# A change to a kernel

A Trainium2 kernel in raw Bass. Each change is traced through the code before it is run; then its result is given, and at the end why.

## The inputs

From the reference program:

~~~python
kernel_name = 'mk_decoder_postln_d1_seqx_r4_be1f2b'
~~~

The reference program's inputs, by name, type and shape:

~~~text
x: float32 [16, 128, 256]
ctx_1024: float32 [16, 128, 256]
L0_attn_Wq: float32 [256, 256]
L0_attn_bq: float32 [256]
L0_attn_Wk: float32 [256, 256]
L0_attn_bk: float32 [256]
L0_attn_Wv: float32 [256, 256]
L0_attn_bv: float32 [256]
L0_attn_Wo: float32 [256, 256]
L0_attn_bo: float32 [256]
L0_attn_ln_g: float32 [256]
L0_attn_ln_b: float32 [256]
L0_xattn_Wq: float32 [256, 256]
L0_xattn_bq: float32 [256]
L0_xattn_Wk: float32 [256, 256]
L0_xattn_bk: float32 [256]
L0_xattn_Wv: float32 [256, 256]
L0_xattn_bv: float32 [256]
L0_xattn_Wo: float32 [256, 256]
L0_xattn_bo: float32 [256]
L0_ffn_wg1: float32 [256, 64]
L0_ffn_bg1: float32 [64]
L0_ffn_wg2: float32 [64, 8]
L0_ffn_w_in: float32 [8, 256, 512]
L0_ffn_w_out: float32 [8, 512, 256]
~~~

## The kernel

This version passes the check below. Parts that the changes do not touch are left out, as marked.

~~~python
from contextlib import ExitStack
import numpy as np
import concourse.bass as bass
from concourse import mybir
f32 = mybir.dt.float32
f16 = mybir.dt.float16
bf16 = mybir.dt.bfloat16
ACT = mybir.ActivationFunctionType
ALU = mybir.AluOpType
AX = mybir.AxisListType
NB, S, D = 16, 128, 256
NH, DH = 16, 16
NE, HID, G = 8, 512, 64
P = 128
KC = D // P
# ... lines 16 to 19 left out
GT = 2
EARLY = 12
HALVES = 2
TW = HALVES * P
MAXT = (2 * NB * S + NE * (TW - 1)) // TW
NX = 8
MAXC = -(-MAXT * HALVES // NB) * NB
# ... lines 27 to 31 left out
FO, FQ2, FO2, NFL = 0, 256, 512, 768
SO, SK2, SO2 = 768, 1280, 1792
RQV, RO, RV2, RO2, NROW = 0, 512, 768, 1024, 1280
VK, VK2, VQ2, VG, VB, NVEC = 0, 2, 4, 6, 8, 10
def decoder_layer(nc, x, ctx, wpack, rows, vecs, wg1, bg1, wg2, w_in, w_out, out):
# ... lines 37 to 39 left out
    with es:
# ... lines 41 to 44 left out
        def sem(name):
            return es.enter_context(nc.semaphore(name))
        ident = sb("ident", [P, P])
        identb = sb("identb", [P, P], bf16)
        blockmask = sb("blockmask", [P, P])
        mask2 = sb("mask2", [P, 2])
        bq2m = sb("bq2m", [P, 2, KC])
        pick = sb("pick", [P, 4, P], bf16)
        onesq = sb("onesq", [P, 2, 32])
        mean = sb("mean", [P, P])
        neghalf = sb("neghalf", [P, NB])
        rowb = sb("rowb", [P, NROW])
        vec = sb("vec", [P, NVEC])
        bv2 = sb("bv2", [P, KC])
        weights = sb("weights", [P, 4096])
        wh = weights[:, 0:KC * NHL // 2].bitcast(f16).rearrange("p (k n) -> p k n", k=KC)
        wl = weights[:, KC * NHL // 2:KC * NHL].bitcast(f16).rearrange("p (k n) -> p k n", k=KC)
        wf = weights[:, KC * NHL:KC * (NHL + NFL)].rearrange("p (k n) -> p k n", k=KC)
# ... lines 63 to 65 left out
        XCTh = pair("XCTh", [P, 2 * KC, P], f16)
        XCTl = pair("XCTl", [P, 2 * KC, P], f16)
        XB = pair("XB", [P, D])
        QV = pair("QV", [P, 2 * D])
        qmax = pair("qmax", [P, NH])
        QS = pair("QS", [P, D])
        QE = pair("QE", [P, D])
        qsum = pair("qsum", [P, NH])
        qrec = pair("qrec", [P, NH])
        kmax = pair("kmax", [P, KC])
# ... lines 76 to 78 left out
        krec = pair("krec", [P, KC])
        QKT = pair("QKT", [P, 2 * KC, P])
        ST = pair("ST", [P, KC, P])
        OT = pair("OT", [P, KC, P])
# ... lines 83 to 86 left out
        R = pair("R", [P, 2, D])
        R1, R2 = ([r[:, k, :] for r in R] for k in range(2))
        X1 = pair("X1", [P, D])
        X1T = pair("X1T", [P, KC, P])
        K2 = pair("K2", [P, KC, P])
        V2 = pair("V2", [P, NH, 32])
# ... lines 93 to 100 left out
        NT = pair("NT", [P, 2, KC, P])
        O2T = [t[:, 0, :, :] for t in NT]
        X2 = pair("X2", [P, D])
        X2T = pair("X2T", [P, KC, P])
        rows_all = sb("rows_all", [P, NB, D])
        EX = [rows_all[:, 8 * p:8 * p + 8, :].rearrange("q b d -> q (b d)")
# ... lines 107 to 116 left out
        GG = scratch[0:G, 0:NB * P]
# ... lines 118 to 136 left out
        before = sb("before", [P, P], f16)
# ... lines 138 to 177 left out
        HOT = [weights[:, 1024 * k:1024 * k + 1024].bitcast(f16).rearrange("p (b t) -> p b t", b=NB) for k in range(2)]
        COLS, ONEHOT = (weights[:, 2048 + 1024 * n:2048 + 1024 * n + NB * MAXC].bitcast(f16)
# ... lines 180 to 188 left out
        bank = [es.enter_context(nc.psum_tensor(f"bank{i}", [P, 512], f32)) for i in range(8)]
        def chunks(t, n, w=P):
            return t[:, 0:n * w].rearrange("p (c w) -> p c w", c=n)
# ... lines 192 to 197 stand in the diff
        s_wo_fold, s_mean_ps, s_wo_mid = sem("s_wo_fold"), sem("s_mean_ps"), sem("s_wo_mid")
        s_wsp_h, s_wsp_l = sem("s_wsp_h"), sem("s_wsp_l")
# ... lines 200 to 202 left out
        s_qv_ps, s_k_ps, s_qv_sb, s_qmax = sem("s_qv_ps"), sem("s_k_ps"), sem("s_qv_sb"), sem("s_qmax")
        s_qs, s_qe, s_qsum, s_qrec, s_qn = sem("s_qs"), sem("s_qe"), sem("s_qsum"), sem("s_qrec"), sem("s_qn")
        s_km, s_knb, s_ke, s_krec = sem("s_km"), sem("s_knb"), sem("s_ke"), sem("s_krec")
        s_qk_ps, s_qkT, s_st_ps, s_st = sem("s_qk_ps"), sem("s_qkT"), sem("s_st_ps"), sem("s_st")
# ... lines 207 to 237 left out
        B_XC, B_QV, B_KK, B_QK, B_ST, B_O, B_S0, B_AO, B_X1, B_KV = 4, 0, 7, 0, 1, 3, 4, 6, 3, 2
        B_Q2, B_Q2B, B_MT, B_PV, B_AO2, B_X2, B_GH, B_BO2, B_FOLD = 5, 0, 5, 7, 1, 0, 6, 5, 6
        NAT_BANK, SC_BANK = (0, 7, 6, 5), (2, 1, 4, 3)
        B_LG, B_LG3, B_PL, B_PL3, B_TAB, B_GATE = 2, 5, 3, 4, 6, 4
        def past(row, back):
            return not isinstance(row, int) or row >= back
        def split3(pe, dst, a_h, a_l, b_h, b_l, n=KC):
            for c in range(n):
# ... lines 246 to 255 stand in the diff
        block = es.enter_context(nc.Block())
        @block.sync
        def _(sp):
            sp.dma_start(vec[:], vecs).then_inc(s_vec_ld, 16)
            sp.dma_start(stage[:, :, 0:512], wpack[:, :, 0:512]).then_inc(s_w_ld[0], 16)
            def load(half, p):
                sp.dma_start(XC[p][:, 0:KC, :].rearrange("p k d -> p (k d)"), x_v[half, p]).then_inc(s_xld[p], 16)
# ... lines 263 to 274 stand in the diff
            sp.wait_ge(s_blank, 2)
            sp.dma_start(x2d[NB * S:NB * S + 1], blank[0:1, :]).then_inc(s_spare, 16)
            def emit(step, b, p, half):
                if step == "load" and past(b, 2):
                    sp.wait_ge(s_xcT, b - 1)
                    sp.wait_ge(s_xb, b - 1)
                    load(half, p)
                if step == "weights" and b >= 2:
                    if b >= 4:
                        sp.wait_ge(s_ewl, b - 3)
                    else:
                        sp.wait_ge(s_wsp_l, KC * 3)
                    sp.dma_start(EWF[p].rearrange("p (k n) -> p k n", k=(KC, HC)[p]), (w_in, w_out)[p][half - 1])\
                      .then_inc(s_ewld[p], 16)
                if step == "keep":
                    sp.wait_ge(s_x2, b + 1)
# ... lines 291 to 297 stand in the diff
            for g in range(NB // GT):
                sp.dma_start(PT[0][:, GT * g:GT * g + GT, :],
                             parts[0:NB * S].rearrange("(b s) d -> s b d", s=S)[:, GT * g:GT * g + GT, :])\
                  .then_inc(s_yld[g], 16)
            for g in range(NB // GT):
                sp.wait_ge(s_fy, GT * (g + 1))
                sp.dma_start(out.rearrange("b p d -> p b d")[:, GT * g:GT * g + GT, :],
                             rows_all[:, GT * g:GT * g + GT, :]).then_inc(s_outs, 16)
            sp.wait_ge(s_outs, 16 * (NB // GT))
        @block.gpsimd
        def _(pool):
            pool.memset(ident[:], 0.0).then_inc(s_cst, 1)
            pool.memset(identb[:], 0.0).then_inc(s_cst, 1)
            pool.memset(blockmask[:], 1.0).then_inc(s_cst, 1)
            pool.memset(pick[:], 0.0).then_inc(s_cst, 1)
            pool.memset(neghalf[:], -0.5).then_inc(s_cst, 1)
            pool.memset(mean[:], 1.0 / D).then_inc(s_cst, 1)
            pool.memset(onesq[:], 0.0).then_inc(s_cst, 1)
            for p in range(2):
                pool.memset(NM[p][:], 0.0).then_inc(s_cst, 1)
                pool.memset(V2[p][:], 0.0).then_inc(s_cst, 1)
            pool.wait_ge(s_cst, 11)
            for t in (ident, identb):
                pool.affine_select(out=t[:], in_=t[:], compare_op=ALU.not_equal, fill=1.0, base=0,
                                   pattern=[[-1, P]], channel_multiplier=1).then_inc(s_cstb, 1)
# ... lines 323 to 344 left out
            pool.affine_select(out=before[:], in_=before[:], compare_op=ALU.is_ge, fill=0.0, base=-1,
                               pattern=[[1, P]], channel_multiplier=-1).then_inc(s_cstb, 1)
            pool.affine_select(out=lower[:], in_=lower[:], compare_op=ALU.is_ge, fill=0.0, base=-1,
                               pattern=[[1, NE], [-1, NE]], channel_multiplier=0).then_inc(s_cstb, 1)
# ... lines 349 to 351 left out
            def norm(n, p, b, src, dst, signal):
                power(n, p, b)
                pool.wait_ge(s_cstb, 6)
                pool.wait_ge(s_rs[n], b + 1)
                pool.tensor_scalar(dst, src, mv[n][p][:, 0:1], rstd[n][p][:], ALU.subtract, ALU.mult).then_inc(signal, 1)
            def emit(step, b, p, half):
                if step == "qs":
                    pool.wait_ge(s_qmax, b + 1)
                    if past(b, 2):
                        pool.wait_ge(s_qe, b - 1)
                    pool.tensor_tensor(QS[p][:].rearrange("p (h d) -> p h d", h=NH),
                                       QV[p][:, 0:D].rearrange("p (h d) -> p h d", h=NH),
                                       qmax[p][:].unsqueeze(2).to_broadcast([P, NH, DH]),
                                       ALU.subtract).then_inc(s_qs, 1)
                if step == "qn":
                    pool.wait_ge(s_qrec, b + 1)
                    pool.tensor_tensor(QE[p][:].rearrange("p (h d) -> p h d", h=NH),
# ... lines 369 to 375 stand in the diff
                        pool.wait_ge(s_r1, b - 1)
                    pool.tensor_tensor(XB[p][:], XC[p][:, 0:KC, :].rearrange("p k d -> p (k d)"), rowb[:, RO:RO + D], ALU.add)\
                        .then_inc(s_xb, 1)
                if step == "pw0":
                    if past(b, 2):
                        pool.wait_ge(s_r1, b - 1)
                    power(0, p, b)
                if step == "n1":
                    if past(b, 2):
                        pool.wait_ge(s_x1T, b - 1)
                        pool.wait_ge(s_x1b, b - 1)
                    norm(1, p, b, R1[p], X1[p][:], s_x1)
                if step == "x1b":
                    pool.wait_ge(s_bo2_fold, 1)
                    if past(b, 4):
                        pool.wait_ge(s_r2, b - 3)
                    pool.wait_ge(s_x1, b + 1)
                    pool.tensor_tensor(XR[b % 4], X1[p][:], rowb[:, RO2:RO2 + D], ALU.add)\
                        .then_inc(s_x1b, 1)
                if step == "nr":
                    pool.wait_ge(s_cstb, 6)
                    pool.wait_ge(s_nt, b + 1)
                    pool.tensor_scalar(NT[p][:, 1, :, :], NT[p][:, 1, :, :], -1.0, 2.0, ALU.mult, ALU.add).then_inc(s_two, 1)
                    pool.wait_ge(s_two, b + 1)
                    pool.tensor_tensor(O2T[p], O2T[p], NT[p][:, 1, :, :], ALU.mult).then_inc(s_o2T, 1)
                if step == "n2":
                    if past(b, 2):
# ... lines 403 to 409 stand in the diff
                for f in range(HALVES):
                    pool.nop(nofuse=True)
# ... lines 412 to 430 left out
            def sum_of_choices(g):
                rows = slice(GT * g, GT * g + GT)
                pool.wait_ge(s_yld[g], 32)
                pool.tensor_tensor(rows_all[:, rows, :], PT[0][:, rows, :], PT[1][:, rows, :], ALU.add).then_inc(s_fadd, 1)
            for g in range(NB // GT):
                rows = slice(GT * g, GT * g + GT)
# ... lines 437 to 439 left out
                pool.tensor_tensor(frs[:, rows], fve[:, rows], neghalf[:, 0:GT], ALU.pow).then_inc(s_frs, 1)
        @block.scalar
        def _(act):
            act.preload_act_table_set("natural_log_exp_and_others")
            def weights_high(q):
                cols = (slice(0, 512), slice(512, 768), slice(768, 1280))[q]
                act.wait_ge(s_w_ld[q], 16)
                act.activation(wh[:, :, cols], stage[:, :, cols], ACT.Copy, scale=PSCALE).then_inc(s_wsp_h, 1)
            weights_high(0)
            def gate_hidden(g):
                act.wait_ge(s_gcp, 4 * g + 4)
                act.wait_ge(s_g_ld, 48)
                act.activation(GG[:, 512 * g:512 * g + 512], GG[:, 512 * g:512 * g + 512], ACT.Gelu,
                               bias=bg1_c[:], scale=2.0).then_inc(s_gg, 1)
            def copy(dst, src, signal, scale=1.0):
                act.activation(dst, src, ACT.Copy, scale=scale).then_inc(signal, 1)
            def emit(step, b, p, half):
                if step == "XCTh":
                    act.wait_ge(s_xcT, b + 1)
                    if past(b, 2):
                        act.wait_ge(s_qv_ps, b - 1)
# ... lines 461 to 469 stand in the diff
                        act.wait_ge(s_qk_ps, b - 1)
                        act.wait_ge(s_krec, b - 1)
                    for c in range(KC):
                        act.activation(KE[p][:, c, :], bank[B_KK][:, c * P:(c + 1) * P], ACT.Exp,
                                       bias=knb[p][:, c:c + 1], scale=1.0 / PSCALE,
                                       accum_out=ksum[p][:, c:c + 1]).then_inc(s_ke, 1)
                if step == "qe":
                    act.wait_ge(s_qs, b + 1)
                    if past(b, 2):
                        act.wait_ge(s_qk_ps, b - 1)
                    act.activation(QE[p][:], QS[p][:], ACT.Exp).then_inc(s_qe, 1)
                if step == "qkT":
# ... lines 482 to 530 left out
                if step == "rec":
# ... lines 532 to 534 left out
                    act.activation(RS[p][:], LS[p][:], ACT.Exp, scale=-1.0).then_inc(s_rec, 1)
# ... lines 536 to 538 left out
                if step == "X2T":
                    act.wait_ge(s_x2T, b + 1)
                    if past(b, 2):
                        act.wait_ge(s_gh, b - 1)
                    copy(X2T[p][:], chunks(bank[B_X2], KC), s_x2sb)
                if step == "gcp":
                    act.wait_ge(s_gh, b + 1)
                    copy(GG_v[:, half, p, :], bank[B_GH][0:G, 0:P], s_gcp)
# ... lines 547 to 553 stand in the diff
            act.activation(LE[:], L[:], ACT.Exp).then_inc(s_le, 1)
            act.activation(second[:], ahead_of[:], ACT.Exp, scale=-1.0).then_inc(s_le, 1)
            act.preload_act_table(ACT.Gelu)
# ... lines 557 to 561 left out
            def hidden(t):
# ... lines 563 to 566 left out
                for g in range(2):
                    for dst, signal in ((HF, s_hf), (HH, s_hh)):
                        act.activation(dst[t % 2][:, 2 * g:2 * g + 2, :], chunks(bank[2 * (t % 2) + g], 2, TW),
                                       ACT.Gelu, scale=2.0 / WSCALE).then_inc(signal, 1)
# ... lines 571 to 585 left out
            for b in range(NB):
                if b % GT == 0:
                    act.wait_ge(s_fnm, b // GT + 1)
                act.activation(rows_all[:, b, :], rows_all[:, b, :], ACT.Identity, scale=frs[:, b:b + 1],
                               bias=fnm[:, b:b + 1]).then_inc(s_fy, 1)
        @block.vector
        def _(dve):
            chain = [0]
            def small(op):
                chain[0] += 1
                op.then_inc(s_prep, 1)
                dve.wait_ge(s_prep, chain[0])
            def weights_low(q):
                dve.wait_ge(s_wsp_h, q + 1)
                cols = (slice(0, 512), slice(512, 768), slice(768, 1280))[q]
                for c in range(KC):
# ... lines 602 to 620 stand in the diff
                small(dve.tensor_copy(along[:], along_i[:]))
                small(dve.tensor_copy(spare_f[:], spare_i[:]))
# ... lines 623 to 625 left out
                small(dve.tensor_scalar(bounds[:], along[:, 0:NE], float(TW), None, ALU.mult))
            def stats(n, p, b, src):
                if past(b, 2):
                    dve.wait_ge((s_rs[0], s_x1, s_x2)[n], b - 1)
                dve.bn_stats(bst[n][p][:], src).then_inc(s_bs[n], 1)
                dve.wait_ge(s_cstb, 6)
# ... lines 632 to 635 left out
                dve.tensor_scalar(veps[n][p][:], mv[n][p][:, 1:2], grow, grow * EPS, ALU.mult, ALU.add).then_inc(s_ve[n], 1)
            def choose(lo, hi, ps):
                n = hi - lo
                rows = slice(lo, hi)
# ... lines 640 to 651 left out
                dve.tensor_tensor(selh[:, rows, :], sel[:, 0, rows, :], sel[:, 1, rows, :], ALU.add).then_inc(s_sel, 1)
                small(dve.tensor_tensor(L[:, rows, :], logits, wide(highest[:, 0, rows]), ALU.subtract))
            def rank_and_place(lo, hi, ps):
                n = hi - lo
                rows = slice(lo, hi)
                place = ps[:, 0:n * NE].rearrange("p (b e) -> p b e", b=n)
                small(dve.tensor_tensor(spick[:, :, rows, :], sel[:, :, rows, :],
                                        place.unsqueeze(1).to_broadcast([P, 2, n, NE]), ALU.mult))
                small(dve.tensor_reduce(rank[:, :, rows], spick[:, :, rows, :], AX.X, ALU.add))
                small(dve.tensor_scalar(column[:, :, rows], rank[:, :, rows], 1.0 / P, -(P - 1) / 2 / P, ALU.mult, ALU.add))
                small(dve.tensor_scalar(column[:, :, rows], column[:, :, rows], MAGIC, None, ALU.add))
                small(dve.tensor_scalar(column[:, :, rows], column[:, :, rows], MAGIC, None, ALU.subtract))
                small(dve.scalar_tensor_tensor(place_h[:, :, rows], column[:, :, rows], -float(P), rank[:, :, rows],
                                               ALU.mult, ALU.add))
            def one_hot_rows(lo, hi):
                for k in range(2):
                    dve.tensor_tensor(HOT[k][:, lo:hi, :], along_h[:].unsqueeze(1).to_broadcast([P, hi - lo, P]),
                                      place_h[:, k, lo:hi].unsqueeze(2).to_broadcast([P, hi - lo, P]), ALU.is_equal)                       .then_inc(s_hot, 1)
            def emit(step, b, p, half):
                first = isinstance(b, int) and b == 0
# ... lines 672 to 679 stand in the diff
                    dve.wait_ge(s_qv_ps, b + 1)
                    if past(b, 2):
                        dve.wait_ge(s_qs, b - 1)
                        dve.wait_ge(s_st_ps, b - 1)
                    dve.scalar_tensor_tensor(QV[p][:], bank[B_QV][:, :], 1.0 / PSCALE, rowb[:, RQV:RQV + 2 * D],
                                             ALU.mult, ALU.add).then_inc(s_qv_sb, 1)
                if step == "kmax":
                    if first:
                        dve.wait_ge(s_vec_ld, 16)
                    dve.wait_ge(s_k_ps, b + 1)
                    dve.tensor_reduce(kmax[p][:], chunks(bank[B_KK], KC), AX.X, ALU.max).then_inc(s_km, 1)
                    dve.wait_ge(s_km, 2 * b + 1)
                    dve.scalar_tensor_tensor(kmax[p][:], kmax[p][:], 1.0 / PSCALE, vec[:, VK:VK + KC],
                                             ALU.mult, ALU.add).then_inc(s_km, 1)
                    dve.wait_ge(s_km, 2 * b + 2)
# ... lines 695 to 702 stand in the diff
                                      ALU.max).then_inc(s_qmax, 1)
                if step == "qsum":
                    dve.wait_ge(s_qe, b + 1)
                    dve.tensor_reduce(qsum[p][:], QE[p][:].rearrange("p (h d) -> p h d", h=NH), AX.X,
                                      ALU.add).then_inc(s_qsum, 1)
                    dve.wait_ge(s_qsum, b + 1)
                    if past(b, 2):
                        dve.wait_ge(s_qn, b - 1)
                    dve.reciprocal(qrec[p][:], qsum[p][:]).then_inc(s_qrec, 1)
                if step == "krec":
# ... lines 713 to 723 stand in the diff
                        dve.wait_ge(s_o_ps, b - 1)
                    for c in range(KC):
# ... lines 726 to 733 stand in the diff
                if step == "R1":
                    dve.wait_ge(s_ao_ps, b + 1)
                    dve.wait_ge(s_xb, b + 1)
                    dve.wait_ge(s_rs[0], b + 1)
                    if past(b, 2):
                        dve.wait_ge(s_x1, b - 1)
                    dve.scalar_tensor_tensor(R1[p], bank[B_AO][:, 0:D], rstd[0][p][:], XB[p][:], ALU.mult, ALU.add)\
# ... lines 741 to 746 stand in the diff
                    dve.wait_ge(s_r1, b + 1)
                    stats(1, p, b, R1[p])
                if step == "QM1":
                    dve.wait_ge(s_q2_ps, b + 1)
                    if past(b, 2):
                        dve.wait_ge(s_sc, 4 * b - 4)
                    for q in range(2):
                        dve.tensor_scalar(QM[p][:, 1, q, :], bank[B_Q2B][:, 0:P], mask2[:, q:q + 1],
                                          bq2m[:, q, 1:2], ALU.mult, ALU.add).then_inc(s_qm1, 1)
                    if first:
# ... lines 757 to 764 left out
                if step == "O2T":
# ... lines 766 to 768 left out
                    dve.tensor_tensor(NT[p][:].rearrange("p h c t -> p h (c t)"),
                                      bank[B_PV][:, :].rearrange("p (h n) -> p h n", h=2),
                                      RS[p][:].rearrange("p c t -> p (c t)").unsqueeze(1).to_broadcast([P, 2, D]),
                                      ALU.mult).then_inc(s_nt, 1)
                if step == "R2":
# ... lines 774 to 777 left out
                    dve.tensor_tensor(R2[p], bank[B_AO2][:, 0:D], XR[b % 4], ALU.add).then_inc(s_r2, 1)
                if step == "ewl" and b >= 2:
                    dve.wait_ge(s_ewh, b - 1)
                    dve.scalar_tensor_tensor(EW_v[:, half - 1, 1, p, :], EWF[p], WSCALE, EW_v[:, half - 1, 0, p, :],
                                             ALU.mult, ALU.subtract).then_inc(s_ewl, 1)
                if step == "s2":
                    dve.wait_ge(s_r2, b + 1)
                    stats(2, p, b, R2[p])
                    if b == NB - 1:
                        dve.wait_ge(s_l_ps, EARLY // 4)
                        choose(0, EARLY, bank[B_LG])
                        dve.wait_ge(s_cnt_ps, 1)
# ... lines 790 to 796 stand in the diff
            small(dve.tensor_tensor(ahead_of[:], highest[:, 0, :], highest[:, 1, :], ALU.subtract))
            dve.wait_ge(s_prep, chain[0])
# ... lines 799 to 801 left out
            small(dve.tensor_tensor(over[:], total.unsqueeze(2).to_broadcast([P, NE, NE]),
                                    bounds[:].unsqueeze(1).to_broadcast([P, NE, NE]), ALU.is_gt))
            small(dve.tensor_reduce(ntile[:], over[:], AX.X, ALU.add))
            small(dve.tensor_tensor(ahead[:], lower[:], ntile[:].unsqueeze(1).to_broadcast([P, NE, NE]), ALU.mult))
            small(dve.tensor_reduce(start[:], ahead[:], AX.X, ALU.add))
            rank_and_place(EARLY, NB, bank[B_PL3])
            small(dve.tensor_tensor(spick[:], sel[:], start[:].unsqueeze(1).unsqueeze(1).to_broadcast([P, 2, NB, NE]), ALU.mult))
# ... lines 809 to 815 left out
            for g in range(NB // 4):
                rows = slice(4 * g, 4 * g + 4)
# ... lines 818 to 879 left out
            def shift_rows(g):
                rows = slice(GT * g, GT * g + GT)
# ... lines 882 to 884 left out
            for g in range(NB // GT):
                rows = slice(GT * g, GT * g + GT)
# ... lines 887 to 902 left out
        def _(pe):
            def w(t, col, width):
                return lambda c: t[:, c, col:col + width]
            def feature_major(dst, col, th, tl):
                for f in range(KC):
                    last = split3(pe, dst[:, f * P:(f + 1) * P],
# ... lines 909 to 914 left out
            def full(dst, a, b):
                for c in range(KC):
                    last = pe.matmul(dst, a(c), b(c), start=(c == 0), stop=(c == KC - 1))
                return last
            def turn(dst, src, n):
                for c in range(n):
                    last = pe.transpose(dst[:, c * P:(c + 1) * P], src(c), ident[:])
                return last
            def through(signal, each, part, at):
                if isinstance(at, int):
                    at = min(at, NB - 1)
                    if at < 0:
                        return
                pe.wait_ge(signal, each * at + part)
            def gate_logits(g):
                pe.wait_ge(s_gg, g + 1)
                ps, at = (bank[B_LG], 0) if g < EARLY // 4 else (bank[B_LG3], EARLY)
                for b in range(4 * g, 4 * g + 4):
                    last = pe.matmul(ps[:, (b - at) * NE:(b - at + 1) * NE], GG[:, b * P:(b + 1) * P], wg2_f[:],
# ... lines 934 to 938 left out
            def counts_before():
# ... lines 940 to 942 left out
                for b in range(EARLY - 1):
                    last = count(bank[B_PL][:, (b + 1) * NE:EARLY * NE], b, EARLY - 1 - b, False, b == EARLY - 2)
                last.then_inc(s_cnt_ps, 1)
# ... lines 946 to 949 left out
            def emit(step, b, p, half):
                counted = isinstance(b, int)
                first = counted and b == 0
                if step == "xcT":
                    if first:
                        pe.wait_ge(s_cstb, 1)
# ... lines 956 to 962 left out
                if step == "qv":
                    if first:
                        pe.wait_ge(s_wsp_l, KC)
                    pe.wait_ge(s_xcTl, b + 1)
# ... lines 967 to 973 stand in the diff
                if step == "kk":
                    if first:
                        pe.wait_ge(s_wsp_l, 2 * KC)
                    pe.wait_ge(s_xcTl, b + 1)
                    through(s_nt, 1, 1, b - 4)
                    if counted:
# ... lines 980 to 995 stand in the diff
                    through(s_ex, 4, 1, b - 2)
                    if counted:
                        through(s_k2, 2, 2, b - 1)
                        through(s_v2, 1, 1, b - 1)
                    feature_major(bank[B_KV], CK2, XCTh[p][:, KC:2 * KC, :], XCTl[p][:, KC:2 * KC, :])
                    token_major(bank[B_KV][:, D:2 * D], CV2, D, XCTh[p][:, KC:2 * KC, :], XCTl[p][:, KC:2 * KC, :])\
                        .then_inc(s_kv_ps, 1)
                if step == "qk":
                    pe.wait_ge(s_qn, b + 1)
                    pe.wait_ge(s_ke, 2 * b + 2)
                    through(s_mx, 4, 1, b - 2)
# ... lines 1007 to 1013 stand in the diff
                if step == "st":
                    pe.wait_ge(s_qkT, b + 1)
# ... lines 1016 to 1018 left out
                        through(s_st, 2, 2, b - 1)
                    for c in range(KC):
# ... lines 1021 to 1029 stand in the diff
                    through(s_xcTl, 1, 1, b + 1)
                    if counted:
                        through(s_bs[0], 1, 1, b - 1)
# ... lines 1033 to 1036 left out
                    for c in range(KC):
                        last = pe.matmul(bank[B_S0][:, c * P:(c + 1) * P], QKT[p][:, c, :], ST[p][:, c, :],
                                         start=True, stop=True)
                    last.then_inc(s_o_ps, 1)
                if step == "ao":
# ... lines 1042 to 1048 left out
                    full(bank[B_AO][:, 0:D], lambda c: OT[p][:, c, :], lambda c: wf[:, c, FO:FO + D]).then_inc(s_ao_ps, 1)
# ... lines 1050 to 1056 left out
                if step == "q2":
# ... lines 1058 to 1066 left out
                    for f in range(KC):
                        last = full(bank[(B_Q2, B_Q2B)[f]][:, 0:P], lambda c: wf[:, c, FQ2 + f * P:FQ2 + (f + 1) * P],
                                    lambda c: X1T[p][:, c, :])
                    last.then_inc(s_q2_ps, 1)
                if step == "nat":
# ... lines 1072 to 1084 left out
                    for j in range(4):
                        for u in range(4):
                            last = pe.matmul(bank[NAT_BANK[u]][:, j * P:(j + 1) * P], QMb[p][rows32(u), j // 2, j % 2, :],
# ... lines 1088 to 1100 left out
                if step == "sc":
# ... lines 1102 to 1118 left out
                    for c in range(KC):
                        for u in range(4):
                            last = pe.matmul(bank[SC_BANK[u]][:, 2 * c * P:2 * (c + 1) * P], K2[p][rows32(u), c, :],
# ... lines 1122 to 1125 left out
                if step == "pv":
# ... lines 1127 to 1137 left out
                    for q in range(2):
                        for u in range(4):
                            last = pe.matmul(bank[B_PV][rows32(u), D:2 * D], onesq[:, q, :], EX[p][:, u, q:4:2, :],
# ... lines 1141 to 1143 left out
                if step == "ao2":
# ... lines 1145 to 1149 left out
                    full(bank[B_AO2][:, 0:D], lambda c: O2T[p][:, c, :], lambda c: wf[:, c, FO2:FO2 + D]).then_inc(s_ao2, 1)
# ... lines 1151 to 1159 left out
                if step == "gh":
                    if first:
# ... lines 1162 to 1167 left out
                    full(bank[B_GH][0:G, 0:P], lambda c: wg1_f[:, c, :], lambda c: X2T[p][:, c, :]).then_inc(s_gh, 1)
                    if b == NB - 2:
                        for g in range(EARLY // 4):
# ... lines 1171 to 1177 stand in the diff
            pe.matmul(bank[B_PL3][:, 0:(NB - EARLY + 1) * NE], before[:], selh[:, EARLY:NB + 1, :].rearrange("p b e -> p (b e)"),
                      start=False, stop=False)
            for b in range(EARLY, NB):
                last = count(bank[B_PL3][:, (b + 1 - EARLY) * NE:(NB - EARLY + 1) * NE], b, NB - b, False, b == NB - 1)
            last.then_inc(s_cnt_ps, 1)
            for b in range(NB):
                for k in range(2):
# ... lines 1185 to 1187 left out
                    last = pe.matmul(bank[B_TAB][:, 0:MAXC], HOT[k][:, b, :], COLS[:, k, b, :],
                                     start=(n == 0), stop=(n == 2 * NB - 1))
            last.then_inc(s_tab_ps, 1)
            def gate_table():
                for k in range(2):
                    pe.wait_ge(s_colg, 2 * k + 2)
                    for b in range(NB):
                        last = pe.matmul(bank[B_GATE][:, 0:2 * MAXC], HOT[k][:, b, :],
                                         COLG[:, k, b, :, :].rearrange("p v c -> p (v c)"),
                                         start=(k == 0 and b == 0), stop=(k == 1 and b == NB - 1))
                last.then_inc(s_gate_ps, 1)
            def tile_turn(t):
# ... lines 1200 to 1202 left out
                for f in range(HALVES):
                    for c in range(KC):
                        last = pe.transpose(bank[6 + t % 2][:, c * TW + f * P:c * TW + (f + 1) * P],
# ... lines 1206 to 1209 left out
            def up(t, e):
# ... lines 1211 to 1215 left out
                for h in range(HC):
                    last = split3(pe, bank[2 * (t % 2) + h // 2][:, h % 2 * TW:(h % 2 + 1) * TW],
# ... lines 1218 to 1220 left out
            def down(t, e):
# ... lines 1222 to 1228 left out
                for h in range(HC):
                    for i, (a, b) in enumerate(((HH, wo_h), (HH, wo_l), (HL, wo_h))):
                        for f in range(HALVES):
                            last = pe.matmul(bank[4 + t % 2][:, f * D:(f + 1) * D], a[t % 2][:, h, f * P:(f + 1) * P],
# ... lines 1233 to 1251 left out
def kernel(**inputs):
# ... lines 1253 to 1257 left out
    order = ["attn_Wq", "attn_Wv", "attn_Wk", "attn_Wo", "xattn_Wq", "xattn_Wk", "xattn_Wv", "xattn_Wo"]
    wpack = chunked(np.concatenate([a["L0_" + n].T for n in order], axis=1))
    rows = np.concatenate([a["L0_" + n] for n in ("attn_bq", "attn_bv", "attn_bo", "xattn_bv", "xattn_bo")])
# ... lines 1261 to 1282 left out
~~~

## The check

Each version is built for the chip and then run in the instruction-level simulator with its race detector on. The run must end, and the outputs must be finite and agree with the reference within bounds. A version can fail by a data race, a semaphore race, a deadlock, NaN or inf, wrong values, a read of memory that it has not written, or a refusal by the build. The simulator fills memory that was never written with NaN and refuses most reads of bytes that still belong to an earlier tile. The race detector takes semaphore waits and drains, with what follows from them, as order. Queue order serves between TensorE's matmuls and transposes, except in the row-tile case below; on another engine it does not order a compute instruction's write after an earlier compute instruction's read, whatever the distance. It also counts as data races, when nothing orders them, two engines on one PSUM bank and 32-partition quadrant, reads included; two matmuls from different row tiles of one tiling mode into one bank and quadrant; and two Pool instructions in which different Q7 cores both read or both write the same 16 partitions, the cores being counted from each operand's start partition. A wait on an engine's compute instruction covers its earlier compute instructions. Most reads of SBUF or PSUM bytes last written under another tensor's name are refused, padding included.

## Change 1, to the kernel above

~~~diff
--- before.py
+++ after.py
@@ -192,6 +192,7 @@
         s_w_ld = [sem(f"s_w_ld{q}") for q in range(3)]
         s_wo_ld, s_wo2_ld = sem("s_wo_ld"), sem("s_wo2_ld")
         s_rows_ld, s_vec_ld, s_g_ld, s_bv2_ld = sem("s_rows_ld"), sem("s_vec_ld"), sem("s_g_ld"), sem("s_bv2_ld")
+        s_bo_ld, s_bo2_ld = sem("s_bo_ld"), sem("s_bo2_ld")
         s_cst, s_cstb = sem("s_cst"), sem("s_cstb")
         s_prep = sem("s_prep")
         s_bo_ps, s_bo_fold, s_bo2_ps, s_bo2_fold = sem("s_bo_ps"), sem("s_bo_fold"), sem("s_bo2_ps"), sem("s_bo2_fold")
@@ -246,10 +247,15 @@
                 for i, (a, b) in enumerate(((a_h, b_h), (a_h, b_l), (a_l, b_h))):
                     last = pe.matmul(dst, a(c), b(c), start=(c == 0 and i == 0), stop=(c == n - 1 and i == 2))
             return last
-        def pipeline(order, emit):
+        def one(word, emit):
+            step, b = word.split(":")
+            emit(step, int(b), int(b) % 2, int(b) // 2)
+        def pipeline(head, order, emit):
             steps = [(word[:-2], int(word[-1])) for word in order.split()]
             last = max(lag for _, lag in steps)
-            for i in range(NB + last):
+            for word in head.split():
+                one(word, emit)
+            for i in range(3, NB + last):
                 for step, lag in steps:
                     if 0 <= i - lag < NB + 2 * (step in ("weights", "ewh", "ewl")):
                         emit(step, i - lag, (i - lag) % 2, (i - lag) // 2)
@@ -263,12 +269,14 @@
                 sp.dma_start(XC[p][:, KC:2 * KC, :].rearrange("p k d -> p (k d)"), ctx_v[half, p]).then_inc(s_cld[p], 16)
             load(0, 0)
             sp.dma_start(stage[:, :, CK:CK + D], wpack[:, :, CK:CK + D]).then_inc(s_w_ld[1], 16)
-            sp.dma_start(rowb[:], rows.partition_broadcast(P)).then_inc(s_rows_ld, 16)
+            sp.dma_start(rowb[:, RQV:RQV + 2 * D], rows[RQV:RQV + 2 * D].partition_broadcast(P)).then_inc(s_rows_ld, 16)
             load(0, 1)
             sp.dma_start(wf[:, :, FO:FO + 2 * D], wpack[:, :, SO:SO + 2 * D]).then_inc(s_wo_ld, 16)
+            sp.dma_start(rowb[:, RO:RO + D], rows[RO:RO + D].partition_broadcast(P)).then_inc(s_bo_ld, 16)
             sp.dma_start(stage[:, :, CK2:CK2 + 2 * D], wpack[:, :, SK2:SK2 + 2 * D]).then_inc(s_w_ld[2], 16)
             sp.dma_start(wf[:, :, FO2:FO2 + D], wpack[:, :, SO2:SO2 + D]).then_inc(s_wo2_ld, 16)
             sp.dma_start(bv2[:], rows[RV2:RV2 + D].rearrange("(k p) -> p k", p=P), allow_slow_non_contiguous=True).then_inc(s_bv2_ld, 16)
+            sp.dma_start(rowb[:, RO2:RO2 + D], rows[RO2:RO2 + D].partition_broadcast(P)).then_inc(s_bo2_ld, 16)
             sp.dma_start(wg1_f[:], wg1).then_inc(s_g_ld, 16)
             sp.dma_start(bg1_c[:], bg1).then_inc(s_g_ld, 16)
             sp.dma_start(wg2_f[:], wg2).then_inc(s_g_ld, 16)
@@ -291,7 +299,8 @@
                     sp.dma_start(spare_v[half, p], blank[:].unsqueeze(1).to_broadcast([P, MAXC // NB, D])).then_inc(s_spare, 16)
                     sp.dma_start(x2d_v[0][half, p], X2[p][:]).then_inc(s_x2st[p], 16)
                     sp.dma_start(x2d_v[1][half, p], X2[p][:]).then_inc(s_x2st[p], 16)
-            pipeline("load/0 weights/0 keep/7", emit)
+            pipeline("load:2 weights:2",
+                     "load/0 weights/0 keep/7", emit)
             for f in range(HALVES):
                 for r in range(2):
                     sp.wait_ge(s_put[r][f], 16 * len(range(r, MAXT, 2)))
@@ -369,7 +378,7 @@
                                        QE[p][:].rearrange("p (h d) -> p h d", h=NH),
                                        qrec[p][:].unsqueeze(2).to_broadcast([P, NH, DH]),
                                        ALU.mult).then_inc(s_qn, 1)
-                if step == "xb" and past(b, 1) or step == "qn" and isinstance(b, int) and b == 0:
+                if step == "xb":
                     pool.wait_ge(s_bo_fold, 1)
                     pool.wait_ge(s_xld[p], 8 * b + 16 - 8 * p)
                     if past(b, 2):
@@ -403,7 +412,8 @@
                         pool.wait_ge(s_x2T, b - 1)
                         pool.wait_ge(s_x2st[p], 16 * b - 16 * p)
                     norm(2, p, b, R2[p], X2[p][:], s_x2)
-            pipeline("pw0/2 qn/1 n1/2 xb/0 x1b/2 n2/5 nr/4 qs/0", emit)
+            pipeline("qs:0 xb:0 qn:0 qs:1 xb:1 qn:1 pw0:0 n1:0 qs:2 xb:2 x1b:0",
+                     "pw0/2 qn/1 n1/2 xb/0 x1b/2 n2/5 nr/4 qs/0", emit)
             def gather(t):
                 if t >= NX:
                     pool.wait_ge(s_y, 2 * (t - NX) + 2)
@@ -461,9 +471,14 @@
                         act.wait_ge(s_k_ps, b - 1)
                         act.wait_ge(s_kv_ps, b - 1)
                     copy(XCTh[p][:], chunks(bank[B_XC], 2 * KC), s_xcTh)
-                    if isinstance(b, int) and b == 0:
-                        weights_high(1)
-                        weights_high(2)
+                if step == "wh":
+                    weights_high(b)
+                if step == "gw":
+                    act.wait_ge(s_vec_ld, 16)
+                    act.wait_ge(s_bo_ps, 1)
+                    for c in range(KC):
+                        act.activation(wf[:, c, FO:FO + D], wf[:, c, FO:FO + D], ACT.Copy,
+                                       scale=vec[:, VG + c:VG + c + 1]).then_inc(s_wo_fold, 1)
                 if step == "ke":
                     act.wait_ge(s_knb, b + 1)
                     if past(b, 2):
@@ -547,7 +562,8 @@
                 if step == "ewh" and b >= 2:
                     act.wait_ge(s_ewld[p], 8 * b - 8 * p)
                     act.activation(EW_v[:, half - 1, 0, p, :], EWF[p], ACT.Copy, scale=WSCALE).then_inc(s_ewh, 1)
-            pipeline("ex0/4 ex1/4 ex2/4 ex3/4 XCTh/0 qkT/1 X2T/6 K2/2 X1T/2 MTc/3 V2/2 lns/4 rec/4 ewh/0 "
+            pipeline("XCTh:0 wh:1 XCTh:1 wh:2 qe:0 ke:0 gw:0 qkT:0 qe:1 ke:1 OT:0 K2:0 V2:0 XCTh:2 qkT:1 qe:2 ke:2 X1T:0 OT:1 ewh:2 QM0:0",
+                     "ex0/4 ex1/4 ex2/4 ex3/4 XCTh/0 qkT/1 X2T/6 K2/2 X1T/2 MTc/3 V2/2 lns/4 rec/4 ewh/0 "
                           "gcp/6 OT/1 qe/0 ke/0 QM0/2", emit)
             gate_hidden(3)
             act.wait_ge(s_off, 1)
@@ -602,19 +618,21 @@
                     dve.scalar_tensor_tensor(wl[:, c, cols], stage[:, c, cols], PSCALE, wh[:, c, cols],
                                              ALU.mult, ALU.subtract).then_inc(s_wsp_l, 1)
             weights_low(0)
-            def fold():
-                dve.wait_ge(s_rows_ld, 16)
+            def bo_fold():
+                dve.wait_ge(s_bo_ld, 16)
                 dve.wait_ge(s_bo_ps, 1)
                 dve.tensor_tensor(rowb[:, RO:RO + D], bank[B_AO][:, 0:D], rowb[:, RO:RO + D], ALU.add)\
                    .then_inc(s_bo_fold, 1)
-                for c in range(KC):
-                    dve.tensor_scalar(wf[:, c, FO:FO + D], wf[:, c, FO:FO + D], vec[:, VG + c:VG + c + 1],
-                                      None, ALU.mult).then_inc(s_wo_fold, 1)
+            def wo_middle():
                 dve.wait_ge(s_mean_ps, 1)
-                dve.wait_ge(s_wo_fold, KC)
                 for c in range(KC):
                     dve.tensor_tensor(wf[:, c, FO:FO + D], wf[:, c, FO:FO + D], bank[B_AO][:, D:2 * D], ALU.subtract)\
                        .then_inc(s_wo_mid, 1)
+            def masks():
+                dve.wait_ge(s_cstb, 6)
+                small(dve.tensor_reduce(mask2[:], blockmask[:, 0:P:DH].rearrange("p (a q) -> p q a", q=2), AX.X, ALU.add))
+                for q in range(2):
+                    small(dve.tensor_scalar(bq2m[:, q, :], vec[:, VQ2:VQ2 + KC], mask2[:, q:q + 1], None, ALU.mult))
             def constants():
                 dve.wait_ge(s_cstb, 12)
                 small(dve.tensor_copy(number_f[:], number[:]))
@@ -672,8 +690,14 @@
                 if step == "XCTl":
                     dve.wait_ge(s_xcTh, b + 1)
                     dve.tensor_tensor(XCTl[p][:], chunks(bank[B_XC], 2 * KC), XCTh[p][:], ALU.subtract).then_inc(s_xcTl, 1)
-                    if first:
-                        weights_low(1)
+                if step == "wl":
+                    weights_low(b)
+                if step == "bofold":
+                    bo_fold()
+                if step == "womid":
+                    wo_middle()
+                if step == "masks":
+                    masks()
                 if step == "qvsb":
                     if first:
                         dve.wait_ge(s_rows_ld, 16)
@@ -695,8 +719,6 @@
                     if past(b, 2):
                         dve.wait_ge(s_ke, 2 * b - 2)
                     dve.tensor_tensor(knb[p][:], vec[:, VK:VK + KC], kmax[p][:], ALU.subtract).then_inc(s_knb, 1)
-                    if first:
-                        weights_low(2)
                 if step == "qmax":
                     dve.wait_ge(s_qv_sb, b + 1)
                     dve.tensor_reduce(qmax[p][:], QV[p][:, 0:D].rearrange("p (h d) -> p h d", h=NH), AX.X,
@@ -713,11 +735,6 @@
                     dve.wait_ge(s_ke, 2 * b + 2)
                     dve.reciprocal(krec[p][:], ksum[p][:]).then_inc(s_krec, 1)
                 if step == "STm":
-                    if first:
-                        dve.wait_ge(s_cstb, 6)
-                        small(dve.tensor_reduce(mask2[:], blockmask[:, 0:P:DH].rearrange("p (a q) -> p q a", q=2), AX.X, ALU.add))
-                        for q in range(2):
-                            small(dve.tensor_scalar(bq2m[:, q, :], vec[:, VQ2:VQ2 + KC], mask2[:, q:q + 1], None, ALU.mult))
                     dve.wait_ge(s_st_ps, b + 1)
                     dve.wait_ge(s_krec, b + 1)
                     if past(b, 2):
@@ -726,8 +743,6 @@
                         dve.scalar_tensor_tensor(ST[p][:, c, :], bank[B_ST][:, c * P:(c + 1) * P],
                                                  krec[p][:, c:c + 1], blockmask[:], ALU.mult, ALU.mult)\
                            .then_inc(s_st, 1)
-                    if first:
-                        fold()
                 if step == "s0":
                     dve.wait_ge(s_o_ps, b + 1)
                     stats(0, p, b, bank[B_S0][:, 0:D])
@@ -741,6 +756,7 @@
                        .then_inc(s_r1, 1)
                 if step == "s1":
                     if first:
+                        dve.wait_ge(s_bo2_ld, 16)
                         dve.wait_ge(s_bo2_ps, 1)
                         dve.tensor_tensor(rowb[:, RO2:RO2 + D], bank[B_BO2][:, 0:D], rowb[:, RO2:RO2 + D], ALU.add)\
                            .then_inc(s_bo2_fold, 1)
@@ -790,7 +806,8 @@
                         rank_and_place(0, EARLY, bank[B_PL])
                         dve.wait_ge(s_ao2, NB)
                         one_hot_rows(0, EARLY)
-            pipeline("mx0/3 mx1/3 mx2/3 mx3/3 XCTl/0 R2/5 s2/5 ewl/1 STm/1 O2T/4 qvsb/0 qmax/0 s0/1 kmax/0 "
+            pipeline("XCTl:0 wl:1 qvsb:0 qmax:0 kmax:0 bofold:0 XCTl:1 wl:2 qsum:0 krec:0 masks:0 qvsb:1 qmax:1 kmax:1 womid:0 STm:0 qsum:1 krec:1 s0:0 R1:0 s1:0 XCTl:2 STm:1 qvsb:2 qmax:2 kmax:2 qsum:2 krec:2 s0:1 R1:1 s1:1 QM1:0",
+                     "mx0/3 mx1/3 mx2/3 mx3/3 XCTl/0 R2/5 s2/5 ewl/1 STm/1 O2T/4 qvsb/0 qmax/0 s0/1 kmax/0 "
                           "QM1/2 R1/1 qsum/0 s1/1 krec/0", emit)
             dve.wait_ge(s_l_ps, 4)
             choose(EARLY, NB, bank[B_LG3])
@@ -967,7 +984,8 @@
                     through(s_x2sb, 1, 1, b - 6)
                     if counted:
                         through(s_mx, 4, 1, b - 3)
-                        through(s_qkT, 1, 1, b - 1)
+                        if b != 1:
+                            through(s_qkT, 1, 1, b - 1)
                         through(s_qm1, 2, 2, b - 3)
                         through(s_qv_sb, 1, 1, b - 1)
                     token_major(bank[B_QV][:, :], CQV, 2 * D, XCTh[p], XCTl[p]).then_inc(s_qv_ps, 1)
@@ -980,16 +998,21 @@
                         through(s_ke, 2, 2, b - 1)
                         through(s_mx, 4, 2, b - 3)
                     feature_major(bank[B_KK], CK, XCTh[p], XCTl[p]).then_inc(s_k_ps, 1)
-                    if first:
-                        pe.wait_ge(s_wo_ld, 16)
-                        pe.wait_ge(s_vec_ld, 16)
-                        pe.wait_ge(s_cstb, 6)
-                        full(bank[B_AO][:, 0:D], lambda c: vec[:, VB + c:VB + c + 1].to_broadcast([P, P]),
-                             lambda c: wf[:, c, FO:FO + D]).then_inc(s_bo_ps, 1)
-                        pe.wait_ge(s_bv2_ld, 16)
-                        pe.wait_ge(s_wo2_ld, 16)
-                        full(bank[B_BO2][:, 0:D], lambda c: bv2[:, c:c + 1].to_broadcast([P, P]),
-                             lambda c: wf[:, c, FO2:FO2 + D]).then_inc(s_bo2_ps, 1)
+                if step == "bo":
+                    pe.wait_ge(s_wo_ld, 16)
+                    pe.wait_ge(s_vec_ld, 16)
+                    pe.wait_ge(s_cstb, 6)
+                    full(bank[B_AO][:, 0:D], lambda c: vec[:, VB + c:VB + c + 1].to_broadcast([P, P]),
+                         lambda c: wf[:, c, FO:FO + D]).then_inc(s_bo_ps, 1)
+                if step == "bo2":
+                    pe.wait_ge(s_bv2_ld, 16)
+                    pe.wait_ge(s_wo2_ld, 16)
+                    full(bank[B_BO2][:, 0:D], lambda c: bv2[:, c:c + 1].to_broadcast([P, P]),
+                         lambda c: wf[:, c, FO2:FO2 + D]).then_inc(s_bo2_ps, 1)
+                if step == "mean":
+                    pe.wait_ge(s_wo_fold, KC)
+                    pe.wait_ge(s_bo_fold, 1)
+                    full(bank[B_AO][:, D:2 * D], lambda c: mean[:], lambda c: wf[:, c, FO:FO + D]).then_inc(s_mean_ps, 1)
                 if step == "kv2":
                     if first:
                         pe.wait_ge(s_wsp_l, 3 * KC)
@@ -1007,7 +1030,7 @@
                     if counted:
                         through(s_qkT, 1, 1, b - 1)
                         through(s_qm1, 2, 2, b - 2)
-                        through(s_qv_sb, 1, 1, b)
+                        through(s_qv_sb, 1, 1, max(b, 1))
                         through(s_x2sb, 1, 1, b - 6)
                     turn(bank[B_QK], lambda c: QE[p][:, c * P:(c + 1) * P], KC)
                     turn(bank[B_QK][:, D:2 * D], lambda c: KE[p][:, c, :], KC).then_inc(s_qk_ps, 1)
@@ -1021,9 +1044,6 @@
                         last = pe.matmul(bank[B_ST][:, c * P:(c + 1) * P], QKT[p][:, KC + c, :],
                                          QV[p][:, D + c * P:D + (c + 1) * P], start=True, stop=True)
                     last.then_inc(s_st_ps, 1)
-                    if first:
-                        pe.wait_ge(s_wo_fold, KC)
-                        full(bank[B_AO][:, D:2 * D], lambda c: mean[:], lambda c: wf[:, c, FO:FO + D]).then_inc(s_mean_ps, 1)
                 if step == "oT":
                     pe.wait_ge(s_st, 2 * b + 2)
                     through(s_x1sb, 1, 1, b - 1)
@@ -1171,7 +1191,8 @@
                             gate_logits(g)
                     if b == NB - 1:
                         counts_before()
-            pipeline("xcT/0 qk/1 ao2/5 x1T/2 x2T/6 pv/4 mT/3 st/1 qv/0 gh/6 oT/1 kk/0 q2/2 ao/1 sc/3 nat/2 "
+            pipeline("xcT:0 qv:0 kk:0 bo:0 xcT:1 bo2:0 qv:1 kk:1 qk:0 mean:0 kv2:0 st:0 oT:0 ao:0 xcT:2 qk:1 st:1 qv:2 kk:2 x1T:0 oT:1 ao:1 q2:0 kv2:1 nat:0",
+                     "xcT/0 qk/1 ao2/5 x1T/2 x2T/6 pv/4 mT/3 st/1 qv/0 gh/6 oT/1 kk/0 q2/2 ao/1 sc/3 nat/2 "
                          "kv2/1", emit)
             gate_logits(3)
             pe.wait_ge(s_sel, 2)
~~~

### Trace

1. The hunks in order:
- Two new semaphores, `s_bo_ld` and `s_bo2_ld`.
- `pipeline` gets a hand-ordered `head` and its loop starts at i=3.
- The `rowb` load is split into columns 0:512, 512:768 and 1024:1280.
- SP head.
- Pool: `xb` becomes a plain step, plus a head.
- ACT: `wh` and `gw` (in-place scale of `wf` FO columns), plus a head.
- DVE: `fold` is split into `bo_fold` and `wo_middle`; `masks` and `wl` steps; the inline first-trip blocks go; `s1` waits for `s_bo2_ld`; a head.
- PE: `qv` skips the `s_qkT` wait at b=1; `bo`, `bo2` and `mean` become steps (banks 6, 5, 6); `qk` waits for `max(b, 1)`; a head.

2. Does each head hold exactly the trips with b+lag <= 2?
- SP: load:2 and weights:2; lower b emit nothing there.
- Pool: qs and xb 0-2, qn 0-1, pw0, n1 and x1b 0. All present once.
- ACT: XCTh, qe and ke 0-2; qkT and OT 0-1; K2, V2, X1T and QM0 0; ewh:2. All present.
- DVE: XCTl, qvsb, qmax, kmax, qsum and krec 0-2; STm, s0, R1 and s1 0-1; QM1:0. ewl:2 falls at i=3, inside the loop.
- PE: xcT, qv and kk 0-2; qk, st, oT, ao and kv2 0-1; x1T, q2 and nat 0.
Nothing is lost or doubled.

3. `rowb` bytes. Columns 768:1024 are no longer loaded. Printed readers take RQV 0:512, RO 512:768 and RO2 1024:1280; `bv2` comes from `rows` itself. `qvsb` waits `s_rows_ld` 16, `bo_fold` waits `s_bo_ld` 16 and `s1` waits `s_bo2_ld` 16. Pool reads RO after `s_bo_fold` and RO2 after `s_bo2_fold`. Each semaphore serves one DMA and is waited at its full 16, as the Trainium skill's DMA page asks. No printed line reads the gap.

4. Bank 0 on PE: qv:0, qv:1, qk:0, qk:1, qv:2.
- qv:1 drops `s_qkT` but keeps `through(s_qv_sb, 1, 1, 0)`, value 1, so qvsb:0 has read. No qk has run yet.
- qk:0 waits `s_qv_sb` >= 2, so qvsb:1 has read. With a plain `b` this would have been 1 and a conflict; `max(b, 1)` closes it.
- qk:1 waits `s_qkT` 1 and `s_qv_sb` 2. qv:2 waits `s_qkT` 2.
- At i=3, qk:2 waits `s_qkT` 2, `s_qv_sb` 3 and `s_qm1` 2. Ordered.

5. Bank 6 and `wf`.
- bo:0 reads `wf` after `s_wo_ld` and writes columns 0:256. `gw` waits `s_bo_ps` 1 before overwriting `wf`, which also carries the load.
- bofold waits `s_bo_ps`, reads the bank and raises `s_bo_fold`.
- mean:0 waits `s_wo_fold` 2 and `s_bo_fold` 1, so ACT's writes are done and DVE has left the bank.
- womid lost its `s_wo_fold` wait. `s_mean_ps` comes from a PE matmul behind that wait, so the order follows.
- ao:0's own lines are left out; it still follows mean:0 on PE and womid precedes everything on DVE that consumes ao.
`gw` takes an SBUF fp32 [P,1] scale; the Trainium skill's ScalarE page allows scale as a per-partition pointer. Input and output have identical patterns. Legal.

6. Other banks.
- Bank 7: kk:1 waits `s_ke` 2; ke:0 follows knb:0, which follows the kmax:0 read. kk:2 waits 4.
- Bank 4: qv:0 has waited `s_xcTl` 1 before xcT:1. oT:0 waits `s_xcTl` 2, oT:1 waits 3. The guard of xcT:2 against s0:0 is left out, but oT:0 before xcT:2 is the old relative order too.
- Bank 2: kv2:1 waits `s_k2` 2 and `s_v2` 1.
- Bank 1: st:1 waits `s_st` 2.
- Bank 3: oT:0, x1T:0, oT:1 keep their order; oT:1 waits `s_x1sb` 1.
- Bank 5: bo2:0 is read in s1:0 before its statistics; q2:0 needs X1T:0, derived from those statistics.

7. Deadlock, first part. DVE XCTl:0, wl:1 (ACT XCTh:0, wh:1), then PE kk:0 (`s_wsp_l` 4) and bo:0. DVE kmax:0 and bofold follow. PE xcT:1 feeds ACT XCTh:1, wh:2 and DVE XCTl:1, wl:2. Pool qs:0 needs qmax:0, xb:0 needs bofold; ACT qe:0, ke:0. DVE qsum:0 gives qrec 1, Pool qn:0. PE qv:1 needs XCTl:1, kk:1 needs ke:0. DVE qvsb:1 gives `s_qv_sb` 2, which frees qk:0; ACT gw:0 is already possible, so mean:0 runs and womid:0 passes. No circle.

8. Second part. PE kv2:0 needs `s_wsp_l` 6, done; st:0 needs ACT qkT:0, directly after gw:0. STm:0 releases oT:0. ACT qe:1 needs Pool qs:1 from qmax:1, ke:1 from kmax:1, then OT:0, releasing ao:0. DVE qsum:1, krec:1, s0:0; Pool qn:1 then pw0:0 gives rs[0]=1 for R1:0; s1:0 feeds n1:0. xcT:2 has SP load:2 (`s_xcT` 1, `s_xb` 1). ACT XCTh:2 waits `s_kv_ps` 1, met.

9. Third part. Then qkT:1, st:1, DVE XCTl:2, STm:1; PE qv:2, kk:2; DVE qvsb:2, qmax:2; Pool qs:2; ACT qe:2, ke:2, X1T:0; PE oT:1; DVE s0:1. Does R1:1 hang on rs[0]=2, since pw0:1 is not in Pool's head? Pool's head ends with xb:2 (`s_r1` 1) and x1b:0 (`s_bo2_fold`, `s_x1` 1), both met, and the loop's i=3 opens with pw0:1, fed by s0:1. It closes. ao:1, q2:0, QM0:0, QM1:0, kv2:1 and nat:0 follow. ewh:2 needs only SP weights:2, behind `s_wsp_l` 6.

10. Reused buffers and `small`. XCTl:2 overwrites pair 0 after XCTh:2, which waited `s_qv_ps`, `s_k_ps` and `s_kv_ps` at 1. K2:0 and V2:0 run earlier; Pool's V2 memset precedes `s_cstb`, which PE waited for at 6 before kv2. `small` counts its own calls in `chain`, so `s_prep` counts hold; masks:0 reads `vec` after kmax:0's `s_vec_ld`.

11. The riskiest access is qk:0 into bank 0 after qv:1, closed by `through(s_qv_sb, 1, 1, max(b, 1))`; next is womid without its own fold wait, closed by the mean step's `s_wo_fold` wait. The left-out guards of xcT, ao, nat and q2 leave some doubt. The forecast is that it passes.

Verdict before the run: it passes the check (chance of passing: 85 in 100).

### Result

The version passed the check. It also gave the right result on a Trainium2 chip.

## Why change 1 passed

A near version deadlocked:

~~~text
DeadlockException: Deadlock detected!
simulate(): machine quiescent with 10 timeline(s) still parked — deadlock:
  Core 0: ACT waits for PE, PE waits for ACT.
  Core 0: ACT is stuck at I-1348 (Activation, kernel.py:465): s_o_ps (Sem148) is 1 and must be >= 2. PE I-4609 (Matmult, kernel.py:1058) would add 1, but comes 5 instructions after I-4604, where PE is stuck; 14 more instructions would add to it.
  Core 0: PE is stuck at I-4604 (EventSemaphore, just before kernel.py:1056): s_x1sb (Sem167) is 0 and must be >= 1. ACT I-1358 (Activation, kernel.py:465) would add 1, but comes 6 instructions after I-1348, where ACT is stuck; 15 more instructions would add to it.
[cut]
~~~

From that version to this one:

~~~diff
--- before.py
+++ after.py
@@ -563,5 +563,5 @@
                     act.wait_ge(s_ewld[p], 8 * b - 8 * p)
                     act.activation(EW_v[:, half - 1, 0, p, :], EWF[p], ACT.Copy, scale=WSCALE).then_inc(s_ewh, 1)
-            pipeline("XCTh:0 wh:1 XCTh:1 wh:2 qe:0 ke:0 gw:0 qkT:0 qe:1 ke:1 OT:0 K2:0 V2:0 XCTh:2 qkT:1 OT:1 qe:2 ke:2 X1T:0 ewh:2 QM0:0",
+            pipeline("XCTh:0 wh:1 XCTh:1 wh:2 qe:0 ke:0 gw:0 qkT:0 qe:1 ke:1 OT:0 K2:0 V2:0 XCTh:2 qkT:1 qe:2 ke:2 X1T:0 OT:1 ewh:2 QM0:0",
                      "ex0/4 ex1/4 ex2/4 ex3/4 XCTh/0 qkT/1 X2T/6 K2/2 X1T/2 MTc/3 V2/2 lns/4 rec/4 ewh/0 "
                           "gcp/6 OT/1 qe/0 ke/0 QM0/2", emit)
@@ -807,5 +807,5 @@
                         dve.wait_ge(s_ao2, NB)
                         one_hot_rows(0, EARLY)
-            pipeline("XCTl:0 wl:1 qvsb:0 qmax:0 kmax:0 bofold:0 XCTl:1 wl:2 qsum:0 krec:0 masks:0 qvsb:1 qmax:1 kmax:1 womid:0 STm:0 qsum:1 krec:1 s0:0 R1:0 s1:0 XCTl:2 STm:1 qvsb:2 qmax:2 kmax:2 s0:1 qsum:2 krec:2 R1:1 s1:1 QM1:0",
+            pipeline("XCTl:0 wl:1 qvsb:0 qmax:0 kmax:0 bofold:0 XCTl:1 wl:2 qsum:0 krec:0 masks:0 qvsb:1 qmax:1 kmax:1 womid:0 STm:0 qsum:1 krec:1 s0:0 R1:0 s1:0 XCTl:2 STm:1 qvsb:2 qmax:2 kmax:2 qsum:2 krec:2 s0:1 R1:1 s1:1 QM1:0",
                      "mx0/3 mx1/3 mx2/3 mx3/3 XCTl/0 R2/5 s2/5 ewl/1 STm/1 O2T/4 qvsb/0 qmax/0 s0/1 kmax/0 "
                           "QM1/2 R1/1 qsum/0 s1/1 krec/0", emit)
~~~

The head strings had to be ordered so that no engine waits for a step queued behind its own wait. The tightest place is bank 3, shared by `B_O` and `B_X1`. PE runs `x1T:0 oT:1`. In `oT`, `through(s_x1sb, 1, 1, b - 1)` makes trip 1 wait for `s_x1sb` 1, which ACT raises in X1T:0. ACT's OT:1 needs `s_o_ps` 2, which PE raises at the end of oT:1. ACT must therefore queue X1T:0 before OT:1, and the head has `ke:2 X1T:0 OT:1`.

The near version had `qkT:1 OT:1 qe:2 ke:2 X1T:0`. Its message shows exactly this cycle: ACT at I-1348 with `s_o_ps` 1 of 2, PE at I-4604 with `s_x1sb` 0 of 1, and the raising Activation I-1358 behind the stuck one.

The rule comes from the code and the message: a wait blocks everything later in that engine's stream.

The DVE head also differs: `s0:1` moved behind `qsum:2 krec:2`. The named pair is ACT and PE only. By the code this swap is not in the cycle, since kmax:2 already stood before s0:1 and ke:2 needs nothing later from DVE; the swap alone was not run.

The trace in hindsight. Step 9 decided it: it queues X1T:0 on ACT before PE's oT:1. With step 6's "oT:1 waits `s_x1sb` 1", that is the order the near version broke. Step 9 does not spell out that OT:1 must come after X1T:0, and step 11 ranks the bank 0 access as riskiest instead.

Step 4's bank 0 list leaves out q2:0 (`B_Q2B`) and nat:0 (`NAT_BANK`).

Steps 5, 6 and 11 rest partly on left-out waits in ao, xcT, q2 and nat. The pass settles those for the simulator, and the correct chip result stands beside it.

To carry over. When a software pipeline's first trips are reordered by hand per engine, check each pair of engines that share a bank: the step whose increment frees the other engine must be queued before the step that waits for that engine's next result.
